# A change to a kernel

A Trainium2 kernel in raw Bass. Each change is traced through the code before it is run; then its result is given, and at the end why.

## The inputs

From the reference program:

~~~python
kernel_name = 'mk_gnn_preln_d4_gnn_r32_41ba97'
~~~

The reference program's inputs, by name, type and shape:

~~~text
x: float32 [3125, 128]
src: int32 [103125]
dst: int32 [103125]
edge_attr_64: float32 [103125, 64]
edge_type_100: int32 [103125]
L0_gnn_msg_w1: float32 [192, 128]
L0_gnn_msg_b1: float32 [128]
L0_gnn_msg_w2: float32 [128, 128]
L0_gnn_msg_b2: float32 [128]
L0_gnn_upd_w1: float32 [256, 128]
L0_gnn_upd_b1: float32 [128]
L0_gnn_upd_w2: float32 [128, 128]
L0_gnn_upd_b2: float32 [128]
L1_gnn_W: float32 [128, 128]
L1_gnn_attn: float32 [256]
L1_gnn_rel_emb: float32 [100, 1]
L2_gnn_W: float32 [128, 128]
L2_gnn_b: float32 [128]
L3_gnn_W_self: float32 [128, 128]
L3_gnn_b_self: float32 [128]
L3_gnn_W_neigh: float32 [128, 128]
L3_gnn_b_neigh: float32 [128]
~~~

## The kernel

This version passes the check below. Parts that the changes do not touch are left out, as marked.

~~~python
from contextlib import ExitStack
import concourse.bass as bass
# ... lines 3 to 8 stand in the diff
AX = mybir.AxisListType
ds = bass.ds
P = 128
D = 128
N = 3125
NT = -(-N // P)
NP = NT * P
NR = N - (NT - 1) * P
ED = 64
E = 103125
EC = -(-E // P)
ER = E - (P - 1) * EC
NREL = 100
BINS = NT * NT
ROW = 68
CH = 13
# ... lines 25 to 38 stand in the diff
    def __call__(self, ins):
        ins.then_inc(self.sem, 1)
        self.count += 1
        self.eng.wait_ge(self.sem, self.count if self.i is None else self.i * self.per + self.count)
# ... lines 43 to 48 left out
        self.count = self.base + total * self.per
        return done
def build(nc, x, src, dst, ea, et, w1, b1, w2, b2, u1, c1, u2, c2,
          W1, attn, rel, W2, bb2, Ws, bs, Wn, bn, out):
    sortd = nc.dram_tensor("sorted_rows", [TT * P, ROW], F32, kind=INTERNAL).ap()
    ar = nc.dram_tensor("count_matrices", [(NT + 1) * P * NT, 2 * P], F32, kind=INTERNAL).ap()
# ... lines 55 to 57 left out
    with ExitStack() as top:
        def tsb(name, shape, dt=F32):
            return top.enter_context(nc.sbuf_tensor(name, shape, dt))
        def sem(name):
            return top.enter_context(nc.semaphore(name))
        X = tsb("X", [P, NT, D])
        H = tsb("H", [P, NT, D])
        HT = tsb("HT", [P, NP])
        ident = tsb("ident", [P, P])
        iota128 = tsb("iota128", [P, P])
        stats = tsb("stats", [P, NT, 6])
        mv = tsb("mv", [P, NT, 2])
        rstd = tsb("rstd", [P, NT])
        nbias = tsb("nbias", [P, NT])
        eps = tsb("eps", [P, 1])
        ones = tsb("ones", [P, P])
        DEG = tsb("DEG", [P, NT])
        wl = {}
        for name in ("w1a", "w2", "u1a", "u1b", "u2", "W1", "W2", "WsT", "WnT"):
            wl[name] = tsb("sb_" + name, [P, P])
        w1b = tsb("sb_w1b", [ED, D])
        brow = {}
# ... lines 80 to 83 left out
        def msb(name, shape, dt=F32):
            return mid.enter_context(nc.sbuf_tensor(name, shape, dt))
        table = msb("table", [P, 4, TCOL])
# ... lines 87 to 136 stand in the diff
                def _(dve):
                    for c, (a, b) in enumerate(CUTS[0::2]):
                        nc.vector.tensor_copy(AGT[:, a:b], num[:, 2 * c, 0:b - a])
                @block.scalar
                def _(act):
                    for c, (a, b) in enumerate(CUTS[1::2]):
                        nc.scalar.activation(AGT[:, a:b], num[:, 2 * c + 1, 0:b - a], ACT.Copy)
        with ExitStack() as ctx:
            wraw = [ctx.enter_context(nc.sbuf_tensor("wraw%d" % k, [P, P], F32)) for k in range(2)]
            tp = ctx.enter_context(nc.psum_tensor("ld_tp", [P, 2, BANK], F32))
            s_ld = sem("loads")
            s_ms = sem("memsets")
            s_x = sem("x_padding")
            s_id = sem("identity")
            s_t = sem("w_transposed")
# ... lines 152 to 166 left out
            def _(pool):
                nc.gpsimd.iota(iota128[:], pattern=[[1, P]], base=0, channel_multiplier=0,
                               allow_small_or_imprecise_dtypes=True)
                nc.gpsimd.memset(ident[:], 0.0).then_inc(s_ms, 1)
                pool.wait_ge(s_ms, 1)
                nc.gpsimd.affine_select(out=ident[:], in_=ident[:], compare_op=ALU.not_equal, fill=1.0, base=0,
                                        pattern=[[-1, P]], channel_multiplier=1).then_inc(s_id, 1)
            @block.vector
            def _(dve):
                nc.vector.memset(X[:], 0.0).then_inc(s_x, 1)
# ... lines 177 to 179 left out
                for k, name in enumerate(("WsT", "WnT")):
                    dve.wait_ge(s_t, k + 1)
                    nc.vector.tensor_copy(wl[name][:], tp[:, k, 0:P])
            @block.tensor
            def _(pe):
                pe.wait_ge(s_id, 1)
# ... lines 186 to 192 stand in the diff
            raw = sb("raw", [P, 3, EC], I32)
            hi = sb("hi", [P, 2, EC], I32)
            lo = sb("lo", [P, 3, EC])
            tile = sb("tile", [P, 2, EC])
# ... lines 197 to 205 left out
            with ExitStack() as ctx:
                SUB = 62
                ohd = ctx.enter_context(nc.sbuf_tensor("ohd", [P, 2, SUB, NT], F16))
                ohs = ctx.enter_context(nc.sbuf_tensor("ohs", [P, 2, SUB, NT], F16))
# ... lines 210 to 212 left out
                cnt = ctx.enter_context(nc.sbuf_tensor("cnt", [NT, 8, NT], F32))
                cnti = ctx.enter_context(nc.sbuf_tensor("cnti", [NT, 2, NT], I32))
# ... lines 215 to 251 left out
                def _(act):
                    act.wait_ge(s_z, 2)
                    z = G * 2
                    sv = sortd.rearrange("(n p k) w -> n p (k w)", p=P, k=z)
                    with act.Fori(0, TT // z) as n:
                        act.dma_start(sv[ds(n, 1)].squeeze(0), zrow[:].rearrange("p k w -> p (k w)")).then_inc(s_zd, 16)
                    act.wait_ge(s_zd, 16 * (TT // z))
# ... lines 259 to 283 left out
                def _(dve):
# ... lines 285 to 296 left out
                    for n in range(EC // SUB):
# ... lines 298 to 304 left out
                        ins.then_inc(s_oh, 1)
                    dve.wait_ge(s_mm, EC // SUB)
                    link(nc.vector.tensor_copy(cnt[:, 0:2, :], hist[:, :, 0:NT]))
                    link(nc.vector.tensor_tensor(cnt[:, 2, :], cnt[:, 0, :], cnt[:, 1, :], ALU.add))
                    link(nc.vector.tensor_scalar(cnt[:, 2, :], cnt[:, 2, :], float(P - 1), float(P), ALU.add, ALU.max))
                    link(nc.vector.tensor_copy(cnti[:, 0, :], cnt[:, 2, :]))
# ... lines 311 to 322 stand in the diff
                        for j in range(TCOL):
                            link(nc.vector.tensor_scalar(junk[:], incb[:], kidx[:, k, j:j + 1], None, ALU.is_le,
                                                         ALU.add, accum_out=table[:, k, j:j + 1]))
                    link(nc.vector.tensor_tensor(table[:, 0, :], table[:, 0, :], table[:, 1, :], ALU.is_equal))
# ... lines 327 to 341 left out
                def _(pe):
                    for n in range(EC // SUB):
                        pe.wait_ge(s_oh, n + 1)
                        for c in range(SUB):
                            a = n * SUB + c
                            last = nc.tensor.matmul(hist[:, a % 2, 0:NT], ohs[:, n % 2, c, :], ohd[:, n % 2, c, :],
# ... lines 348 to 361 left out
                def _(pe):
                    for k in range(4):
                        last = nc.tensor.transpose(tp[:, k, :], table[:, k, :], ident[:])
                    last.then_inc(s_t, 1)
                @block.vector
                def _(dve):
                    dve.wait_ge(s_t, 1)
                    nc.vector.tensor_copy(tT[:], tp[:]).then_inc(s_c, 1)
                    dve.wait_ge(s_b, 80)
                    nc.vector.tensor_copy(tilei[:], tf[:])
# ... lines 372 to 380 left out
            with ExitStack() as ctx:
                rows = ctx.enter_context(nc.sbuf_tensor("rows", [P, 2, CH, ROW], F32))
# ... lines 383 to 406 left out
                    def load(i, h, first):
                        if not first:
                            sp.wait_ge(s_sc[h], i * (16 * CH))
                        c0 = (i * 2 + h) * CH
                        sp.dma_start(rows[0:P - 1, h, :, 0:ED],
                                     ea[0:(P - 1) * EC, :].rearrange("(p c) d -> p c d", c=EC)[:, ds(c0, CH), :]).then_inc(s_row[h], 16)
# ... lines 413 to 514 left out
                def _(pool):
                    def step(i):
                        for h in range(2):
# ... lines 518 to 520 left out
                            for c in range(CH):
                                pool.wait_ge(s_int, i * (2 * CH) + h * CH + c + 1)
                                pool.sem_inc(s_go, 1)
                                pool.indirect_dma_start(
                                    sortd, bass.IndirectOffsetOnAxis(ap=posi[:, h, c:c + 1], axis=0),
                                    rows[:, h, c, :], None).then_inc(s_sc[h], 16)
                    step(0)
                    with pool.Fori(1, NCH // 2) as i:
                        step(i)
                    for h in range(2):
                        pool.wait_ge(s_sc[h], 16 * CH * (NCH // 2))
# ... lines 532 to 711 stand in the diff
            AG = ctx.enter_context(nc.sbuf_tensor("AG", [P, NP], F32))
            Y2 = ctx.enter_context(nc.sbuf_tensor("Y2", [P, 2, BANK], F32))
            c02 = ctx.enter_context(nc.sbuf_tensor("c02", [P, 1], F32))
            tp = ctx.enter_context(nc.psum_tensor("u_tp", [P, 2, BANK], F32))
            tr = ctx.enter_context(nc.psum_tensor("u_tr", [1, 2, BANK], F32))
            mm = ctx.enter_context(nc.psum_tensor("u_mm", [P, 2, BANK], F32))
            po = ctx.enter_context(nc.psum_tensor("u_po", [P, 2, BANK], F32))
            s_t = sem("u_transposed")
            s_tc = sem("u_transposed_copied")
            s_a = sem("u_aggregate")
            s_ac = sem("u_aggregate_copied")
            s_h = sem("u_hidden")
            s_y = sem("u_hidden_02")
            s_hc = sem("u_hidden_done")
            s_o = sem("u_out")
            s_x = sem("u_x")
            s_c = sem("u_bias_02")
# ... lines 729 to 731 left out
            def _(pe):
                def turn(c):
# ... lines 734 to 748 left out
                def hidden(c):
                    a, b = CUTS[c]
                    nc.tensor.matmul(mm[:, 1, 0:b - a], wl["u1a"][:], HT[:, a:b], start=True, stop=False)
                    pe.wait_ge(s_ac, c + 1)
                    nc.tensor.matmul(mm[:, 1, 0:b - a], wl["u1b"][:], AG[:, a:b], start=False, stop=True).then_inc(s_h, 1)
# ... lines 754 to 769 left out
            def _(act):
                nc.scalar.activation(c02[:], c1col[:], ACT.Copy, scale=0.2).then_inc(s_c, 1)
                act.wait_ge(s_c, 1)
                for c, (a, b) in enumerate(CUTS):
# ... lines 774 to 776 left out
                    nc.scalar.activation(Y2[:, c % 2, 0:b - a], mm[:, 1, 0:b - a], ACT.Identity, scale=0.2,
                                         bias=c02[:, 0:1]).then_inc(s_y, 1)
            @block.vector
            def _(dve):
                def copy(c):
                    a, b = CUTS[c]
                    dve.wait_ge(s_t, c + 1)
                    nc.vector.tensor_copy(ST[:, a:b], tp[:, c % 2, 0:b - a])
                    nc.vector.tensor_copy(OD[:, a:b], tr[:, c % 2, 0:b - a]).then_inc(s_tc, 1)
                copy(0)
                for c, (a, b) in enumerate(CUTS):
                    if c + 1 < NC:
                        copy(c + 1)
                    dve.wait_ge(s_y, c + 1)
                    nc.vector.scalar_tensor_tensor(ST[:, a:b], mm[:, 1, 0:b - a], c1col[:, 0:1], Y2[:, c % 2, 0:b - a],
                                                   ALU.add, ALU.max).then_inc(s_hc, 1)
                    for t in range(a // P, b // P):
# ... lines 794 to 800 stand in the diff
            ss = lay.enter_context(nc.sbuf_tensor("ss", [P, 3, NT], F32))
            sd = lay.enter_context(nc.sbuf_tensor("sd", [P, NT], F32))
            mn = lay.enter_context(nc.sbuf_tensor("mn", [P, 2], F32))
            MX = lay.enter_context(nc.sbuf_tensor("MX", [P, NP], F32))
            DG = lay.enter_context(nc.sbuf_tensor("DG", [P, NP], F32))
            with ExitStack() as ctx:
                WT = ctx.enter_context(nc.sbuf_tensor("WT", [P, P], F32))
                at = ctx.enter_context(nc.sbuf_tensor("at", [P, 2], F32))
                wa = ctx.enter_context(nc.sbuf_tensor("wa", [P, 2], F32))
                m1 = ctx.enter_context(nc.sbuf_tensor("m1", [P, 1], F32))
                m2 = ctx.enter_context(nc.sbuf_tensor("m2", [1, 1], F32))
                tp = ctx.enter_context(nc.psum_tensor("s_tp", [P, BANK], F32))
                pw = ctx.enter_context(nc.psum_tensor("s_pw", [P, BANK], F32))
                pss = ctx.enter_context(nc.psum_tensor("s_pss", [P, BANK // 2, 2], F32))
                pt = ctx.enter_context(nc.psum_tensor("s_pt", [1, BANK], F32))
                pb = ctx.enter_context(nc.psum_tensor("s_pb", [P, BANK], F32))
# ... lines 817 to 819 left out
                s_ch = sem("a_chain")
                block = ctx.enter_context(nc.Block())
                @block.sync
                def _(sp):
                    with nc.allow_non_contiguous_dma(reason="the attention vector as two columns"):
                        sp.dma_start(at[:], attn.rearrange("(a d) -> d a", a=2)).then_inc(s_ld, 16)
                    sp.wait_ge(s_ld, 16)
# ... lines 827 to 871 left out
                    def load(s, h):
                        a, b = HALF[h]
                        sp.dma_start(ab[:, a:b, :], arv[ds(s, 1), :, a:b, 0:P].squeeze(0)).then_inc(s_ld[h], 16)
# ... lines 875 to 896 left out
                def _(pool):
                    def step(s, first):
                        for h, (a, b) in enumerate(HALF):
                            pool.wait_ge(s_ld[h], s * 16 + 16)
                            if not first:
                                pool.wait_ge(s_dg, s * 2 + h - 1)
                            nc.gpsimd.tensor_tensor(DGv[:, a:b, :], DGv[:, a:b, :], ab[:, a:b, :], ALU.add).then_inc(s_dg, 1)
                    step(0, True)
                    with pool.Fori(1, NT) as s:
                        step(s, False)
# ... lines 907 to 955 left out
                def _(sp):
                    sp.wait_ge(s_mc, 1)
                    sp.dma_start(nodes_row.rearrange("a (t p) -> (a t) p", p=P), dT[:]).then_inc(s_b, 16)
                    sp.wait_ge(s_b, 16)
                    sp.dma_start(RB[:].rearrange("p a n -> p (a n)"),
                                 nodes_row.rearrange("a n -> (a n)").partition_broadcast(P)).then_inc(s_b, 16)
                    sp.wait_ge(s_b, 32)
# ... lines 963 to 992 left out
                    def load(s, h):
                        a, b = HALF[h]
                        sp.dma_start(arb[:, a:b, :, :].rearrange("p q a d -> p (q a d)"),
                                     arv[ds(s, 1), :, a:b, :].squeeze(0).rearrange("p q c -> p (q c)")).then_inc(s_ld[h], 16)
# ... lines 997 to 1044 left out
                    def step(s, first):
                        for h, (a, b) in enumerate(HALF):
                            pool.wait_ge(s_ax, s * 2 + h + 1)
                            if not first:
                                pool.wait_ge(s_dn, s * 2 + h - 1)
                            nc.gpsimd.tensor_tensor(MXv[:, a:b, :], MXv[:, a:b, :], tmp2[:, a:b, :], ALU.add).then_inc(s_dn, 1)
# ... lines 1051 to 1073 left out
            with ExitStack() as ctx:
# ... lines 1075 to 1078 left out
                s_ch = sem("q_chain")
                s_o = sem("q_out")
                s_x = sem("q_x")
                block = ctx.enter_context(nc.Block())
                @block.tensor
                def _(pe):
                    for t in range(NT):
                        last = nc.tensor.matmul(pden[:, t:t + 1], MX[:, t * P:(t + 1) * P], ones[:, 0:1], start=True, stop=True)
                    last.then_inc(s_d, 1)
                    for t in range(NT):
                        if t >= 2:
                            pe.wait_ge(s_x, t - 1)
                        nc.tensor.matmul(po[:, t % 2, 0:D], DG[:, t * P:(t + 1) * P], wl["W1"][:], start=True, stop=True).then_inc(s_o, 1)
                @block.vector
                def _(dve):
                    link = Chain(dve, s_ch)
                    dve.wait_ge(s_d, 1)
                    link(nc.vector.tensor_scalar(rden[:], pden[:, 0:NT], 1e-30, None, ALU.max))
                    link(nc.vector.reciprocal(rden[:], rden[:]))
                    for t in range(NT):
# ... lines 1099 to 1105 stand in the diff
                ab = ctx.enter_context(nc.sbuf_tensor("ab" + tag, [P, R, NT, P], F32))
                hw = ctx.enter_context(nc.sbuf_tensor("hw" + tag, [P, R, D], F32))
                num = ctx.enter_context(nc.psum_tensor("num" + tag, [P, len(CUTS), BANK], F32))
                s_ld = [sem("g_load%d_" % r + tag) for r in range(R)]
                s_w = sem("g_stationary" + tag)
# ... lines 1111 to 1113 left out
                with nc.Block() as block:
                    @block.sync
                    def _(sp):
                        def load(s, r):
                            sp.dma_start(ab[:, r, :, :], arv[ds(s, 1), :, :, 0:P].squeeze(0)).then_inc(s_ld[r], 16)
# ... lines 1119 to 1154 left out
        with ExitStack() as lay:
# ... lines 1156 to 1164 left out
                def _(dve):
                    link = Chain(dve, s_ch)
                    link(nc.vector.tensor_scalar(dinv[:, 2, :], DEG[:], 1.0, None, ALU.add))
                    link(nc.vector.reciprocal(dinv[:, 1, :], dinv[:, 2, :]))
                    dve.wait_ge(s_a, 1)
                    nc.vector.reciprocal(dinv[:, 0, :], dinv[:, 2, :])
                @block.scalar
                def _(act):
                    act.wait_ge(s_ch, 2)
                    nc.scalar.activation(dinv[:, 2, :], dinv[:, 2, :], ACT.Sqrt).then_inc(s_a, 1)
                @block.sync
                def _(sp):
                    sp.dma_start(bbc[:], bb2.partition_broadcast(P)).then_inc(s_l, 16)
                    sp.wait_ge(s_l, 16)
            gather_product("2", dinv[:, 0, :], AGT)
            with ExitStack() as ctx:
# ... lines 1181 to 1194 left out
                def _(pe):
                    for t in range(NT):
                        if t >= 2:
                            pe.wait_ge(s_z, t - 1)
                        nc.tensor.matmul(pb[:, t % 2, 0:D], HT[:, t * P:(t + 1) * P], wl["W2"][:], start=True, stop=True)
                        nc.tensor.matmul(pa[:, t % 2, 0:D], AGT[:, t * P:(t + 1) * P], wl["W2"][:], start=True,
                                         stop=True).then_inc(s_p, 1)
                @block.scalar
                def _(act):
                    for t in range(NT):
# ... lines 1205 to 1207 left out
                        nc.scalar.activation(Y[:, t % 2, :], pb[:, t % 2, 0:D], ACT.Copy, scale=dinv[:, 1, t:t + 1]).then_inc(s_y, 1)
# ... lines 1209 to 1211 left out
                def _(dve):
                    link = Chain(dve, s_ch)
                    for t in range(NT):
                        dve.wait_ge(s_y, t + 1)
                        nc.vector.scalar_tensor_tensor(Z[:, t, :], pa[:, t % 2, 0:D], dinv[:, 0, t:t + 1], Y[:, t % 2, :],
                                                       ALU.mult, ALU.add).then_inc(s_z, 1)
# ... lines 1218 to 1221 left out
                    link(nc.vector.scalar_tensor_tensor(Q[:], Q[:], 2.0, Q[:], ALU.add, ALU.mult))
                    link(nc.vector.tensor_tensor(Z[:], Z[:], Q[:], ALU.mult))
                    link(nc.vector.tensor_scalar(Q[:], Q[:], 2.0, None, ALU.add))
# ... lines 1225 to 1231 stand in the diff
                Z = ctx.enter_context(nc.sbuf_tensor("Z3", [P, 2, D], F32))
                rdeg = ctx.enter_context(nc.sbuf_tensor("rdeg", [P, NT], F32))
                pa = ctx.enter_context(nc.psum_tensor("pa3", [P, 2, BANK], F32))
                pb = ctx.enter_context(nc.psum_tensor("pb3", [P, 2, BANK], F32))
                s_ch = sem("f_chain")
                s_r = sem("f_degree")
                s_p = sem("f_products")
                s_y = sem("f_neighbours")
                s_z = sem("f_sum")
                s_x = sem("f_x")
# ... lines 1242 to 1253 left out
                def _(act):
                    act.wait_ge(s_r, 1)
                    for t in range(NT):
                        act.wait_ge(s_p, t + 1)
                        if t >= 2:
                            act.wait_ge(s_z, t - 1)
                        nc.scalar.activation(Y[:, t % 2, :], pb[:, t % 2, 0:D], ACT.Copy, scale=rdeg[:, t:t + 1]).then_inc(s_y, 1)
# ... lines 1261 to 1298 left out
~~~

## The check

Each version is built for the chip and then run in the instruction-level simulator with its race detector on. The run must end, and the outputs must be finite and agree with the reference within bounds. A version can fail by a data race, a semaphore race, a deadlock, NaN or inf, wrong values, a read of memory that it has not written, or a refusal by the build. The simulator fills memory that was never written with NaN and refuses most reads of bytes that still belong to an earlier tile.

## Change 1, to the kernel above

~~~diff
--- before.py
+++ after.py
@@ -3,6 +3,7 @@
 from concourse import mybir
 F32 = mybir.dt.float32
 F16 = mybir.dt.float16
+BF16 = mybir.dt.bfloat16
 I32 = mybir.dt.int32
 ALU = mybir.AluOpType
 ACT = mybir.ActivationFunctionType
@@ -25,14 +26,17 @@
 NCH = EC // CH
 assert EC % (2 * CH) == 0
 G = 4
-STEPS = -(-(EC + BINS) // G)
-TT = STEPS * G
+RING = 4
+LOOPS = -(-(EC + BINS + NT * (G - 1)) // (G * RING))
+TT = LOOPS * RING * G
 TCOL = -(-TT // P)
 DUMMY = NT * P * NT
 EPS = 1e-5
 BANK = 512
 CUTS = [(a, min(a + BANK, NP)) for a in range(0, NP, BANK)]
 INTERNAL = "Internal"
+def back(i, k, n):
+    return (i + (k - n) // RING if (k - n) // RING else i), (k - n) % RING
 class Chain:
     def __init__(self, eng, sem):
         self.eng, self.sem, self.count, self.i, self.per = eng, sem, 0, None, 0
@@ -87,50 +91,47 @@
         tilei = msb("tilei", [1, 3, TT], I32)
         keep = msb("keep", [P, TT])
         S = msb("S", [P, NT + 1, D + 1])
-        def layernorm(tag, weights=None):
+        s_ln = {name: sem("ln_" + name) for name in ("stats", "root", "h", "turned", "copied", "chain")}
+        NQ = -(-NT // 4)
+        def layernorm(r):
             with ExitStack() as ctx:
-                tp = ctx.enter_context(nc.psum_tensor("ln_tp" + tag, [P, 2, BANK], F32))
-                s_st = sem("ln_stats" + tag)
-                s_var = sem("ln_var" + tag)
-                s_h = sem("ln_h" + tag)
-                s_t = sem("ln_t" + tag)
-                s_c = sem("ln_c" + tag)
-                s_ch = sem("ln_chain" + tag)
+                tp = ctx.enter_context(nc.psum_tensor("ln_tp%d" % r, [P, 2, BANK], F32))
                 block = ctx.enter_context(nc.Block())
                 @block.vector
                 def _(dve):
-                    link = Chain(dve, s_ch)
+                    link = Chain(dve, s_ln["chain"])
+                    link.count = 2 * r
                     for t in range(NT):
                         last = nc.vector.bn_stats(stats[:, t, :], X[:, t, :])
                     link(last)
                     for t in range(NT):
                         last = nc.vector.bn_aggr(mv[:, t, :], stats[:, t, :])
-                    last.then_inc(s_st, 1)
-                    dve.wait_ge(s_var, 1)
+                    last.then_inc(s_ln["stats"], 1)
+                    dve.wait_ge(s_ln["root"], r + 1)
                     link(nc.vector.reciprocal(rstd[:], rstd[:]))
                     nc.vector.scalar_tensor_tensor(nbias[:], mv[:, :, 0], -1.0, rstd[:],
-                                                   ALU.mult, ALU.mult).then_inc(s_st, 1)
-                    for g in range(0, NT, 4):
-                        k = min(4, NT - g)
-                        dve.wait_ge(s_t, g // 4 + 1)
-                        nc.vector.tensor_copy(HT[:, g * P:(g + k) * P], tp[:, g // 4 % 2, 0:k * P]).then_inc(s_c, 1)
+                                                   ALU.mult, ALU.mult).then_inc(s_ln["stats"], 1)
+                    for g in range(NQ):
+                        k = min(4, NT - 4 * g)
+                        dve.wait_ge(s_ln["turned"], r * NQ + g + 1)
+                        nc.vector.tensor_copy(HT[:, 4 * g * P:(4 * g + k) * P], tp[:, g % 2, 0:k * P]).then_inc(s_ln["copied"], 1)
                 @block.scalar
                 def _(act):
-                    act.wait_ge(s_st, 1)
-                    nc.scalar.activation(rstd[:], mv[:, :, 1], ACT.Sqrt, bias=eps[:, 0:1]).then_inc(s_var, 1)
-                    act.wait_ge(s_st, 2)
+                    act.wait_ge(s_ln["stats"], 2 * r + 1)
+                    nc.scalar.activation(rstd[:], mv[:, :, 1], ACT.Sqrt, bias=eps[:, 0:1]).then_inc(s_ln["root"], 1)
+                    act.wait_ge(s_ln["stats"], 2 * r + 2)
                     for t in range(NT):
                         nc.scalar.activation(H[:, t, :], X[:, t, :], ACT.Relu, bias=nbias[:, t:t + 1],
-                                             scale=rstd[:, t:t + 1]).then_inc(s_h, 1)
+                                             scale=rstd[:, t:t + 1]).then_inc(s_ln["h"], 1)
                 @block.tensor
                 def _(pe):
                     for t in range(NT):
-                        pe.wait_ge(s_h, t + 1)
+                        pe.wait_ge(s_ln["h"], r * NT + t + 1)
                         if t % 4 == 0 and t >= 8:
-                            pe.wait_ge(s_c, t // 4 - 1)
+                            pe.wait_ge(s_ln["copied"], r * NQ + t // 4 - 1)
                         last = nc.tensor.transpose(tp[:, t // 4 % 2, (t % 4) * P:(t % 4 + 1) * P], H[:, t, :], ident[:])
                         if t % 4 == 3 or t == NT - 1:
-                            last.then_inc(s_t, 1)
+                            last.then_inc(s_ln["turned"], 1)
         def evacuate(tag, num, AGT):
             with nc.Block() as block:
                 @block.vector
@@ -186,7 +187,7 @@
                 pe.wait_ge(s_ld, 16 * 19)
                 for k in range(2):
                     nc.tensor.transpose(tp[:, k, 0:P], wraw[k][:], ident[:]).then_inc(s_t, 1)
-        layernorm("0")
+        layernorm(0)
         with ExitStack() as srt:
             def sb(name, shape, dt=F32):
                 return srt.enter_context(nc.sbuf_tensor(name, shape, dt))
@@ -311,12 +312,16 @@
                     link(nc.vector.tensor_single_scalar(cnti[:, 1, :], cnti[:, 0, :], 7, ALU.logical_shift_right))
                     link(nc.vector.tensor_copy(cnt[:, 2, :], cnti[:, 1, :]))
                     link(nc.vector.tensor_tensor_scan(cnt[:, 3, :], ones[0:NT, 0:NT], cnt[:, 2, :], 0.0, ALU.mult, ALU.add))
-                    nc.vector.tensor_copy(cnt[:, 7, 0:1], cnt[:, 3, NT - 1:NT]).then_inc(s_rt, 1)
+                    link(nc.vector.tensor_scalar(cnt[:, 7, 2:3], cnt[:, 3, NT - 1:NT], float(G - 1), None, ALU.add))
+                    link(nc.vector.tensor_copy(cnti[:, 0, 0:1], cnt[:, 7, 2:3]))
+                    link(nc.vector.tensor_single_scalar(cnti[:, 1, 0:1], cnti[:, 0, 0:1], -G, ALU.bitwise_and))
+                    nc.vector.tensor_copy(cnt[:, 7, 0:1], cnti[:, 1, 0:1]).then_inc(s_rt, 1)
                     dve.wait_ge(s_pre, 1)
                     link(nc.vector.tensor_copy(cnt[:, 7, 1:2], pre[:, 0:1]))
                     link(nc.vector.tensor_scalar(cnt[:, 6, :], cnt[:, 3, :], cnt[:, 7, 1:2], None, ALU.add))
                     link(nc.vector.tensor_tensor(cnt[:, 3, :], cnt[:, 6, :], cnt[:, 2, :], ALU.subtract))
                     link(nc.vector.tensor_scalar(cnt[:, 4, :], cnt[:, 3, :], float(P), None, ALU.mult))
+                    link(nc.vector.tensor_tensor(cnt[:, 6, NT - 1:NT], cnt[:, 7, 0:1], cnt[:, 7, 1:2], ALU.add))
                     nc.vector.tensor_tensor(cnt[:, 5, :], cnt[:, 4, :], cnt[:, 0, :], ALU.add).then_inc(s_st, 1)
                     dve.wait_ge(s_bo, 80)
                     for k in range(3):
@@ -532,180 +537,259 @@
         with ExitStack() as ctx:
             def sb(name, shape, dt=F32):
                 return ctx.enter_context(nc.sbuf_tensor(name, shape, dt))
-            NB = 2
-            PN = sb("PN", [P, NT + 1, D])
-            rt = sb("rt", [P, NB, G, ROW])
-            mov = sb("mov", [P, 4, 3 * P + 1])
-            ohs = sb("ohs_e", [P, 4, P])
-            eT = sb("eT", [ED, 4, P])
-            dT = sb("dT", [P, 4, P])
-            y02 = sb("y02", [P, 4, P])
-            acc = sb("acc", [P, 4, 2 * P])
-            pq = ctx.enter_context(nc.psum_tensor("pq", [P, 2, 4, P], F32))
-            px = ctx.enter_context(nc.psum_tensor("px", [P, 2, BANK], F32))
-            pm = ctx.enter_context(nc.psum_tensor("pm", [P, 2, BANK], F32))
+            def pb(name, shape, dt=F32):
+                return ctx.enter_context(nc.psum_tensor(name, shape, dt))
+            PN = sb("PN", [P, NT + 1, 3, D], BF16)
+            pr = sb("pr", [P, 2, 2, D])
+            iota16 = sb("iota16", [P, P], BF16)
+            ident16 = sb("ident16", [P, P], BF16)
+            rt = sb("rt", [P, RING, G, ROW])
+            ohd = sb("ohd_e", [P, RING, G, P], BF16)
+            ohw = sb("ohw_e", [P, RING, G, P])
+            ohs = sb("ohs_e", [P, RING, G, P])
+            ohs16 = sb("ohs16_e", [P, RING, G, P], BF16)
+            dT = sb("dT", [P, 2, G, P], BF16)
+            eT = sb("eT", [ED, 2, G, P])
+            y02 = sb("y02", [P, 2, G, P])
+            hid = sb("hid", [P, 2, G, D + 1])
+            acc = sb("acc", [P, G, 2 * P])
+            pdt = pb("pdt", [P, 2 * G, P], BF16)
+            pet = pb("pet", [P, G, P])
+            px = pb("px", [P, 2, G, P])
+            pm = pb("pm", [P, 2, 2, 2 * P])
+            ps = pb("ps", [P, 2, BANK])
             s_pn = sem("e_pn")
             s_pc = sem("e_pn_copied")
-            s_rt = [sem("e_rows_a"), sem("e_rows_b")]
-            s_oh = sem("e_onehots")
-            s_tp = sem("e_transposed")
-            s_tc = sem("e_transposes_copied")
+            s_pr = sem("e_pn_parts")
+            s_k = sem("e_constants")
+            s_rt = [sem("e_rows%d" % r) for r in range(RING)]
+            s_od = sem("e_dst_onehots")
+            s_os = sem("e_src_onehots")
+            s_o16 = sem("e_src_onehots16")
+            s_td = sem("e_dst_turned")
+            s_te = sem("e_features_turned")
+            s_cd = sem("e_dst_copied")
+            s_ce = sem("e_features_copied")
             s_x = sem("e_hidden")
             s_y = sem("e_hidden_02")
             s_g = sem("e_leaky")
-            s_m = sem("e_products")
+            s_m = sem("e_pair_products")
             s_acc = sem("e_accumulated")
-            s_w = [sem("e_written%d" % k) for k in range(4)]
-            s_one = sem("e_ones")
-            s_sa = sem("e_sums")
+            s_sp = sem("e_group_sums")
+            s_sa = sem("e_sums_added")
+            s_w = [sem("e_written%d" % k) for k in range(G)]
+            s_ro = sem("e_rows_out")
+            s_go = sem("e_pool_passed")
             block = ctx.enter_context(nc.Block())
-            assert STEPS % NB == 0
-            LOOPS = STEPS // NB
-            K = NB * G
             sv = sortd.rearrange("(n j p) w -> n p j w", p=P, j=G)
+            GROUPS = LOOPS * RING
             @block.sync
             def _(sp):
-                def load(n, b):
-                    sp.dma_start(rt[:, b, :, :], sv[ds(n, 1)].squeeze(0)).then_inc(s_rt[b], 16)
-                def step(i, last):
-                    for k in range(K):
-                        n = i * K + k
-                        row = nc.sync.value_load(tilei[0:1, 2, ds(n, 1)], min_val=0, max_val=DUMMY + 3)
-                        sp.wait_ge(s_acc, n + 1)
-                        sp.dma_start(ar[ds(row, P, NT), :], acc[:, k % 4, :]).then_inc(s_w[k % 4], 16)
-                        if k % G == G - 1 and not last:
-                            load(i * NB + NB + k // G, k // G)
-                for b in range(NB):
-                    load(b, b)
+                def load(n, r):
+                    sp.dma_start(rt[:, r, :, :], sv[ds(n, 1)].squeeze(0)).then_inc(s_rt[r], 16)
+                def step(i, k, more):
+                    n = i * RING + k
+                    rows = [nc.sync.value_load(tilei[0:1, 2, ds(n * G + j, 1)], min_val=0, max_val=DUMMY + 3) for j in range(G)]
+                    for j in range(G):
+                        sp.wait_ge(s_acc, n * G + j + 1)
+                        sp.dma_start(ar[ds(rows[j], P, NT), :], acc[:, j, :]).then_inc(s_w[j], 16)
+                    if more:
+                        sp.wait_ge(s_ro, n + 1)
+                        load(n + RING, k)
+                for r in range(RING):
+                    load(r, r)
                 with sp.Fori(0, LOOPS - 1) as i:
-                    step(i, False)
-                step(LOOPS - 1, True)
-                for k in range(4):
-                    sp.wait_ge(s_w[k], 16 * TT // 4)
+                    for k in range(RING):
+                        step(i, k, True)
+                for k in range(RING):
+                    step(LOOPS - 1, k, False)
+                for k in range(G):
+                    sp.wait_ge(s_w[k], 16 * TT // G)
+            @block.gpsimd
+            def _(pool):
+                def step(i, k, first):
+                    n = i * RING + k
+                    pool.wait_ge(s_rt[k], i * 16 + 16)
+                    if not first:
+                        pool.wait_ge(s_sp, n - RING + 1)
+                        pool.wait_ge(s_o16, n - RING + 1)
+                    pool.sem_inc(s_go, 1)
+                    for j in range(G):
+                        last = nc.gpsimd.tensor_scalar(ohs[:, k, j, :], iota128[:], rt[:, k, j, ED + 1:ED + 2], None, ALU.is_equal)
+                    last.then_inc(s_os, 1)
+                    pool.wait_ge(s_os, n + 1)
+                    pool.sem_inc(s_ro, 1)
+                for k in range(RING):
+                    step(0, k, True)
+                with pool.Fori(1, LOOPS) as i:
+                    for k in range(RING):
+                        step(i, k, False)
             @block.scalar
             def _(act):
-                def step(i, first):
-                    for k in range(K):
-                        n = i * K + k
-                        act.wait_ge(s_tp, n + 1)
-                        if not (first and k < 4):
-                            act.wait_ge(s_x, n - 3)
-                        nc.scalar.activation(dT[:, k % 4, :], pq[:, k % 2, 0, :], ACT.Copy)
-                        nc.scalar.activation(eT[:, k % 4, :], pq[0:ED, k % 2, 1, :], ACT.Copy).then_inc(s_tc, 1)
-                        if first and k == 0:
-                            continue
-                        half(i, k - 1)
-                def half(i, k):
-                    n = i * K + k
+                def copies(i, k, first):
+                    n = i * RING + k
+                    if not (first and k < 2):
+                        act.wait_ge(s_x, n - 1)
+                    act.wait_ge(s_td, n + 1)
+                    nc.scalar.activation(dT[:, k % 2, :, :], pdt[:, 0:G, :], ACT.Copy).then_inc(s_cd, 1)
+                    act.wait_ge(s_te, n + 1)
+                    nc.scalar.activation(eT[:, k % 2, :, :], pet[0:ED, :, :], ACT.Copy).then_inc(s_ce, 1)
+                    if not first:
+                        act.wait_ge(s_m, 2 * (n - RING) + 2)
+                    act.wait_ge(s_os, n + 1)
+                    nc.scalar.activation(ohs16[:, k, :, :], ohs[:, k, :, :], ACT.Copy).then_inc(s_o16, 1)
+                def scaled(i, k, first):
+                    n = i * RING + k
                     act.wait_ge(s_x, n + 1)
-                    nc.scalar.activation(y02[:, k % 4, :], px[:, k % 2, 0:D], ACT.Copy, scale=0.2).then_inc(s_y, 1)
-                step(0, True)
+                    if not (first and k < 2):
+                        act.wait_ge(s_g, n - 1)
+                    nc.scalar.activation(y02[:, k % 2, :, :], px[:, k % 2, :, :], ACT.Copy, scale=0.2).then_inc(s_y, 1)
+                def step(i, k, first):
+                    copies(i, k, first)
+                    if not (first and k < 1):
+                        scaled(i, k - 1, first)
+                for k in range(RING):
+                    step(0, k, True)
                 with act.Fori(1, LOOPS) as i:
-                    step(i, False)
-                half(LOOPS - 1, K - 1)
+                    for k in range(RING):
+                        step(i, k, False)
+                scaled(LOOPS - 1, RING - 1, False)
             @block.tensor
             def _(pe):
                 for t in range(NT):
                     if t >= 2:
                         pe.wait_ge(s_pc, t - 1)
-                    nc.tensor.matmul(px[:, t % 2, 0:D], HT[:, t * P:(t + 1) * P], wl["w1a"][:], start=True, stop=False)
-                    nc.tensor.matmul(px[:, t % 2, 0:D], ones[0:1, :], brow["b1"][:], start=False, stop=True).then_inc(s_pn, 1)
-                pe.wait_ge(s_pc, NT + 1)
-                def transposes(i, k, first):
-                    n = i * K + k
-                    pe.wait_ge(s_oh, n + 1)
-                    if not (first and k < 2):
-                        pe.wait_ge(s_tc, n - 1)
-                    nc.tensor.transpose(pq[:, k % 2, 0, :], mov[:, k % 4, D + 1:2 * D + 1], ident[:])
-                    nc.tensor.transpose(pq[0:ED, k % 2, 1, :], rt[:, k // G, k % G, 0:ED], ident[:]).then_inc(s_tp, 1)
-                def hidden(i, k, dt, first):
-                    n = i * K + k
-                    pe.wait_ge(s_tc, n + 1)
+                    nc.tensor.matmul(px[:, t % 2, 0, :], HT[:, t * P:(t + 1) * P], wl["w1a"][:], start=True, stop=False)
+                    nc.tensor.matmul(px[:, t % 2, 0, :], ones[0:1, :], brow["b1"][:], start=False, stop=True).then_inc(s_pn, 1)
+                pe.wait_ge(s_k, 1)
+                def turn(i, k, first):
+                    n = i * RING + k
+                    pe.wait_ge(s_od, n + 1)
+                    if not (first and k < 1):
+                        pe.wait_ge(s_ce, n)
+                        pe.wait_ge(s_cd, n)
+                    for j in range(G):
+                        last = nc.tensor.transpose(pdt[:, j, :], ohd[:, k, j, :], ident16[:])
+                    last.then_inc(s_td, 1)
+                    for j in range(G):
+                        last = nc.tensor.transpose(pet[0:ED, j, :], rt[:, k, j, 0:ED], ident[:])
+                    last.then_inc(s_te, 1)
+                def hidden(i, k, first):
+                    n = i * RING + k
+                    dt = [nc.tensor.value_load(tilei[0:1, 0, ds(n * G + j, 1)], min_val=0, max_val=NT) for j in range(G)]
+                    pe.wait_ge(s_cd, n + 1)
+                    pe.wait_ge(s_ce, n + 1)
                     if not (first and k < 2):
                         pe.wait_ge(s_g, n - 1)
-                    nc.tensor.matmul(px[:, k % 2, 0:D], eT[:, k % 4, :], w1b[:], start=True, stop=False)
-                    nc.tensor.matmul(px[:, k % 2, 0:D], dT[:, k % 4, :], PN[:, ds(dt, 1), :].rearrange("p a d -> p (a d)"),
-                                     start=False, stop=True).then_inc(s_x, 1)
+                    for j in range(G):
+                        nc.tensor.matmul(px[:, k % 2, j, :], eT[:, k % 2, j, :], w1b[:],
+                                         start=True, stop=False)
+                        for part in range(3):
+                            last = nc.tensor.matmul(px[:, k % 2, j, :], dT[:, k % 2, j, :],
+                                                    PN[:, ds(dt[j], 1), part, :].squeeze(1), start=False, stop=(part == 2))
+                    last.then_inc(s_x, 1)
                 def products(i, k, first):
-                    n = i * K + k
+                    n = i * RING + k
                     pe.wait_ge(s_g, n + 1)
+                    pe.wait_ge(s_o16, n + 1)
                     if not (first and k < 2):
-                        pe.wait_ge(s_acc, n - 1)
-                    nc.tensor.matmul(pm[:, k % 2, 0:3 * P + 1], ohs[:, k % 4, :], mov[:, k % 4, :], start=True,
-                                     stop=True).then_inc(s_m, 1)
-                def step(i, first):
-                    for k in range(K):
-                        transposes(i, k, first)
-                        if not (first and k < 1):
-                            kk = k - 1
-                            dt = nc.tensor.value_load(tilei[0:1, 0, ds(i * K + kk, 1)], min_val=0, max_val=NT)
-                            hidden(i, kk, dt, first)
-                        if not (first and k < 2):
-                            products(i, k - 2, first)
-                step(0, True)
+                        pe.wait_ge(s_sa, n - 1)
+                    for j in range(G):
+                        q = j // 2
+                        if j % 2 == 0 and not (first and k < 1):
+                            pe.wait_ge(s_acc, (n - 1) * G + 2 * q + 2)
+                        nc.tensor.matmul(pm[:, q, j % 2, 0:P], ohs16[:, k, j, :], ohd[:, k, j, :], start=True, stop=True)
+                        last = nc.tensor.matmul(pm[:, q, j % 2, P:2 * P], ohs[:, k, j, :], ohw[:, k, j, :], start=True, stop=True)
+                        if j % 2:
+                            last.then_inc(s_m, 1)
+                    for j in range(G):
+                        last = nc.tensor.matmul(ps[:, k % 2, 0:D + 1], ohs[:, k, j, :], hid[:, k % 2, j, :],
+                                                start=(j == 0), stop=(j == G - 1))
+                    last.then_inc(s_sp, 1)
+                def step(i, k, first):
+                    turn(i, k, first)
+                    if not (first and k < 1):
+                        hidden(*back(i, k, 1), first)
+                    if not (first and k < 2):
+                        products(*back(i, k, 2), first)
+                for k in range(RING):
+                    step(0, k, True)
                 with pe.Fori(1, LOOPS) as i:
-                    step(i, False)
-                dt = nc.tensor.value_load(tilei[0:1, 0, TT - 1:TT], min_val=0, max_val=NT)
-                hidden(LOOPS - 1, K - 1, dt, False)
-                products(LOOPS - 1, K - 2, False)
-                products(LOOPS - 1, K - 1, False)
+                    for k in range(RING):
+                        step(i, k, False)
+                hidden(LOOPS - 1, RING - 1, False)
+                products(LOOPS - 1, RING - 2, False)
+                products(LOOPS - 1, RING - 1, False)
             @block.vector
             def _(dve):
+                nc.vector.tensor_copy(iota16[:], iota128[:])
+                nc.vector.tensor_copy(ident16[:], ident[:])
+                nc.vector.memset(acc[:], 0.0)
+                nc.vector.memset(hid[:], 1.0)
+                link = Chain(dve, s_pr)
                 for t in range(NT):
                     dve.wait_ge(s_pn, t + 1)
-                    nc.vector.tensor_copy(PN[:, t, :], px[:, t % 2, 0:D]).then_inc(s_pc, 1)
-                nc.vector.memset(PN[:, NT, :], 0.0).then_inc(s_pc, 1)
-                nc.vector.memset(acc[:], 0.0).then_inc(s_one, 1)
-                nc.vector.memset(mov[:], 1.0).then_inc(s_one, 1)
-                dve.wait_ge(s_one, 2)
+                    v = px[:, t % 2, 0, :]
+                    link(nc.vector.tensor_copy(PN[:, t, 0, :], v))
+                    link(nc.vector.tensor_tensor(pr[:, t % 2, 0, :], v, PN[:, t, 0, :], ALU.subtract))
+                    nc.vector.tensor_copy(PN[:, t, 1, :], pr[:, t % 2, 0, :]).then_inc(s_pc, 1)
+                    dve.wait_ge(s_pc, t + 1)
+                    nc.vector.tensor_tensor(PN[:, t, 2, :], pr[:, t % 2, 0, :], PN[:, t, 1, :], ALU.subtract)
+                link(nc.vector.memset(PN[:, NT, :, :], 0.0))
+                dve.drain().then_inc(s_k, 1)
+                dve.wait_ge(s_k, 1)
                 def onehots(i, k, first):
-                    n = i * K + k
-                    if k % G == 0:
-                        dve.wait_ge(s_rt[k // G], i * 16 + 16)
-                    if not (first and k < 4):
-                        dve.wait_ge(s_m, n - 3)
-                    r = rt[:, k // G, k % G, :]
-                    nc.vector.tensor_scalar(ohs[:, k % 4, :], iota128[:], r[:, ED + 1:ED + 2], None, ALU.is_equal)
-                    nc.vector.tensor_scalar(mov[:, k % 4, 2 * D + 1:3 * D + 1], iota128[:], r[:, ED:ED + 1],
-                                            r[:, ED + 2:ED + 3], ALU.is_equal, ALU.mult)
-                    nc.vector.tensor_scalar(mov[:, k % 4, D + 1:2 * D + 1], iota128[:], r[:, ED:ED + 1], None,
-                                            ALU.is_equal).then_inc(s_oh, 1)
+                    n = i * RING + k
+                    dve.wait_ge(s_rt[k], i * 16 + 16)
+                    if not first:
+                        dve.wait_ge(s_m, 2 * (n - RING) + 2)
+                    for j in range(G):
+                        last = nc.vector.tensor_scalar(ohd[:, k, j, :], iota16[:], rt[:, k, j, ED:ED + 1], None, ALU.is_equal)
+                    last.then_inc(s_od, 1)
+                    for j in range(G):
+                        nc.vector.tensor_scalar(ohw[:, k, j, :], iota128[:], rt[:, k, j, ED:ED + 1],
+                                                rt[:, k, j, ED + 2:ED + 3], ALU.is_equal, ALU.mult)
                 def leaky(i, k):
-                    n = i * K + k
+                    n = i * RING + k
                     dve.wait_ge(s_y, n + 1)
-                    nc.vector.tensor_tensor(mov[:, k % 4, 0:D], px[:, k % 2, 0:D], y02[:, k % 4, :], ALU.max).then_inc(s_g, 1)
-                def collect(i, k, st, first):
-                    n = i * K + k
-                    dve.wait_ge(s_m, n + 1)
-                    Sv = S[:, ds(st, 1), :].rearrange("p a d -> p (a d)")
+                    nc.vector.tensor_tensor(hid[:, k % 2, :, 0:D], px[:, k % 2, :, :], y02[:, k % 2, :, :], ALU.max).then_inc(s_g, 1)
+                def collect(i, k, first):
+                    n = i * RING + k
+                    st = nc.vector.value_load(tilei[0:1, 1, ds(n * G, 1)], min_val=0, max_val=NT)
+                    for j in range(G):
+                        if j % 2 == 0:
+                            dve.wait_ge(s_m, 2 * n + j // 2 + 1)
+                        if not (first and k < 1):
+                            dve.wait_ge(s_w[j], n * 16)
+                        if not (first and k < 1 and j < 1):
+                            dve.wait_ge(s_acc, n * G + j)
+                        at = n * G + j
+                        nc.vector.scalar_tensor_tensor(acc[:, j, :], acc[:, (j - 1) % G, :],
+                                                       keep[:, at:at + 1] if isinstance(at, int) else keep[:, ds(at, 1)],
+                                                       pm[:, j // 2, j % 2, :], ALU.mult, ALU.add).then_inc(s_acc, 1)
+                    dve.wait_ge(s_sp, n + 1)
                     if not (first and k < 1):
                         dve.wait_ge(s_sa, n)
-                    nc.vector.tensor_tensor(Sv, Sv, pm[:, k % 2, 0:D + 1], ALU.add).then_inc(s_sa, 1)
-                    if not (first and k < 4):
-                        dve.wait_ge(s_w[k % 4], i * 32 + (k // 4) * 16)
+                    Sv = S[:, ds(st, 1), :].squeeze(1)
+                    nc.vector.tensor_tensor(Sv, Sv, ps[:, k % 2, 0:D + 1], ALU.add).then_inc(s_sa, 1)
+                def step(i, k, first, last):
+                    if not last:
+                        onehots(*back(i, k, -1), first and k + 1 < RING)
                     if not (first and k < 1):
-                        dve.wait_ge(s_acc, n)
-                    nc.vector.scalar_tensor_tensor(acc[:, k % 4, :], acc[:, (k - 1) % 4, :], keep_at(i, k),
-                                                   pm[:, k % 2, D + 1:3 * D + 1], ALU.mult, ALU.add).then_inc(s_acc, 1)
-                def keep_at(i, k):
-                    n = i * K + k
-                    return keep[:, n:n + 1] if isinstance(n, int) else keep[:, ds(n, 1)]
-                def step(i, first):
-                    for k in range(K):
-                        onehots(i, k, first)
-                        if not (first and k < 2):
-                            leaky(i, k - 2)
-                        if not (first and k < 3):
-                            st = nc.vector.value_load(tilei[0:1, 1, ds(i * K + k - 3, 1)], min_val=0, max_val=NT)
-                            collect(i, k - 3, st, first)
-                step(0, True)
-                with dve.Fori(1, LOOPS) as i:
-                    step(i, False)
-                for k in (K - 2, K - 1):
-                    leaky(LOOPS - 1, k)
-                for k in (K - 3, K - 2, K - 1):
-                    st = nc.vector.value_load(tilei[0:1, 1, TT - K + k:TT - K + k + 1], min_val=0, max_val=NT)
-                    collect(LOOPS - 1, k, st, False)
+                        leaky(*back(i, k, 1))
+                    if not (first and k < 2):
+                        collect(*back(i, k, 2), first)
+                onehots(0, 0, True)
+                for k in range(RING):
+                    step(0, k, True, False)
+                with dve.Fori(1, LOOPS - 1) as i:
+                    for k in range(RING):
+                        step(i, k, False, False)
+                for k in range(RING):
+                    step(LOOPS - 1, k, False, k == RING - 1)
+                leaky(LOOPS - 1, RING - 1)
+                collect(LOOPS - 1, RING - 2, False)
+                collect(LOOPS - 1, RING - 1, False)
         with ExitStack() as ctx:
             ST = ctx.enter_context(nc.sbuf_tensor("ST", [P, NP], F32))
             OD = ctx.enter_context(nc.sbuf_tensor("OD", [1, NP], F32))
@@ -794,7 +878,7 @@
                         dve.wait_ge(s_o, t + 1)
                         nc.vector.tensor_tensor(X[:, t, :], X[:, t, :], po[:, t % 2, 0:D], ALU.add).then_inc(s_x, 1)
         mid.close()
-        layernorm("1")
+        layernorm(1)
         arv = ar.rearrange("(s p q) c -> s p q c", p=P, q=NT)
         HALF = [(0, 12), (12, NT)]
         with ExitStack() as lay:
@@ -1099,7 +1183,7 @@
                         dve.wait_ge(s_o, t + 1)
                         nc.vector.scalar_tensor_tensor(X[:, t, :], po[:, t % 2, 0:D], rden[:, t:t + 1], X[:, t, :],
                                                        ALU.mult, ALU.add).then_inc(s_x, 1)
-        layernorm("2")
+        layernorm(2)
         def gather_product(tag, scale, AGT):
             with ExitStack() as ctx:
                 R = 5
@@ -1225,7 +1309,7 @@
                     link(nc.vector.reciprocal(Q[:], Q[:]))
                     link(nc.vector.tensor_tensor(Z[:], Z[:], Q[:], ALU.mult))
                     nc.vector.tensor_tensor(X[:], X[:], Z[:], ALU.add)
-            layernorm("3")
+            layernorm(3)
             gather_product("3", None, AGT)
             with ExitStack() as ctx:
                 Y = ctx.enter_context(nc.sbuf_tensor("Y3", [P, 2, D], F32))
~~~

### Trace

1. Hunks in order.
- `BF16` is added.
- `STEPS`/`TT` become `LOOPS`/`TT` with `RING = 4`, and `back` is added.
- `layernorm(r)` shares six semaphores over four calls, on running counts.
- The sort block rounds `cnt[:, 7, 0:1]` up to a multiple of G and writes `cnt[:, 6, NT-1]`.
- The edge block is rewritten in groups of four tiles: PN is three bf16 parts, Pool makes `ohs`, ACT makes `ohs16`. PSUM holds `pdt, pet, px, pm, ps`.
- The call sites become `layernorm(1)`, `(2)`, `(3)`.

2. Constants. EC = 806, BINS = 625, NT = 25. `EC + BINS + NT*3` = 1506, over 16 gives LOOPS = 95, so TT = 1520, 380 groups and TCOL = 12. Every bin has at least one tile, so the real tiles number at most 805 + 625 + 75 = 1505 < 1520. The zeroing loop uses z = 8, and 1520/8 = 190 exactly. Closed.

3. Layernorm counts. Per call: "chain" 2 (`link(last)`, `link(reciprocal)`), "stats" 2, "root" 1, "h" 25, and "turned" at t = 3, 7, ..., 23 and 24, which is 7 = NQ; "copied" is 7. For r = 1, `link.count = 2` makes the first link wait for 3. PE at t = 8 waits for 7+1 copies, so bank 0 is free. At r = 3, g = 6 waits for 28 = 4*7. The counts agree.

4. Alignment in the sort. Total 27: +3 = 30, and 30 & -4 = 28. Each link waits, and the final copy carries `s_rt`, so `pre` sums padded totals. `cnt[:, 3]` is rebuilt from `cnt[:, 6]` before the last column of 6 is overwritten, and `s_st` fires later. Does a group ever mix source tiles? Each start is a sum of multiples of 4, so no. One `st` at `tilei[..., n*G]` serves the whole group. The immediate -4 is an integer on int32, in the style of the neighbouring shift by 7; the Trainium skill gives bitwise immediates as raw 32-bit patterns. How the builder encodes a negative one is not printed, so a small doubt remains.

5. Space. PSUM: `pdt` 8*128*2 = 2048 B, one bank; `pet` one; `px` two; `pm` 2*2*256*4 = 4096 B, two; `ps` two. Total eight, which fits exactly. SBUF for the new block is about 70 KB beside about 90 KB of long-lived tensors, well under the limit. Semaphores: 28 replace 18 here, while layernorm drops from 24 to 6.

6. Prologue. PE fills `px[:, t % 2, 0]` after `s_pc >= t-1`. DVE reads `px` twice, each read linked before the increment of `s_pc`. `PN[:, t, 2, :]` is written after `wait_ge(s_pc, t + 1)` and carries no increment. Who orders it before PE's reads? The linked memset and `drain().then_inc(s_k, 1)` follow it, and PE waits for `s_k`. `pr[:, t%2]` is rewritten two trips later, with linked instructions of the same queue between. `ident16`, `iota16`, `acc` and the ones column of `hid` are also before `s_k`.

7. Operand legality. The `pdt` transposes are bf16 in, bf16 identity, bf16 out, with 128 columns at 256-byte offsets, so each pair fills an aligned word. ACT reading bf16 PSUM is allowed. Pool touches only `iota128`, `rt` and `ohs`, all SBUF. Every matmul has equal dtypes on both sides, such as `eT`/`w1b` fp32, `dT`/`PN` bf16, `ohs16`/`ohd` bf16, `ohs`/`ohw` and `ohs`/`hid` fp32.

8. Start flags inside shared banks. `px[:, b, j]` starts four groups in one bank, one after another. Does the start at j = 1 spoil j = 0? The Trainium skill's PSUM page says the bits are cleared, not the data, and group j = 0 has already stopped. In `pm` every matmul is a lone start/stop. `ps` has its own bank and starts only at j = 0. Closed.

9. PSUM reuse. `turn(n)` waits for `s_cd` and `s_ce >= n`, so copies 0..n-1 are done. `hidden(n)` waits for `s_g >= n-1`, so `leaky(n-2)` has left bank n%2, and ACT read it earlier through `s_y`. `products(n)` for bank q waits for `s_acc >= 4(n-1)+2q+2`: at n = 1, q = 0 that is 2, tiles 0 and 1 of group 0. `collect` waits for `s_m >= 2n+j//2+1`, after both tiles of that bank. `ps` waits for `s_sa >= n-1`. No two engines meet in one bank.

10. SBUF rings. The `rt` slot is read by DVE, Pool and PE. SP reloads it after the `s_acc` of tile 4n+3, which follows DVE's one-hots and PE's transposes, and after `s_ro >= n+1` from Pool. `ohs` waits for `s_sp` and `s_o16 >= n-3`. `ohs16`, `ohd` and `ohw` wait for `s_m >= 2(n-4)+2`, the last pair product of group n-4. `ohw` is written after the `s_od` increment: can PE read it early? `products` waits for `s_g >= n+1`, and `leaky(n)` is later on the DVE queue. `y02` waits for `s_g >= n-1`; `dT` and `eT` wait for `s_x >= n-1`.

11. `hid` is the least guarded. `leaky(n)` waits only for `s_y`, while the `ps` matmuls of n-2 read the same half. In step n+1 `leaky(n)` runs; in step n `collect(n-2)` already waited for `s_sp >= n-1`, which is those matmuls' last. For n = 2: step 2 ran `collect(0)` with `s_sp >= 1`, then step 3 writes half 0. It is ordered.

12. `acc` and DRAM. `collect(n)` slot j waits for `s_w[j] >= 16n`, all n earlier writes, so one DMA per slot is in flight. The last slot count is 16*380, equal to `16 * TT // G`. The DMA and the next tile only both read `acc[:, j]`. The largest dummy row is 80003 + 127*25 = 83178 < 83200. `S` is guarded by `s_sa >= n`.

13. Loop ends. `back(i,0,1)` = (i-1,3); `back(i,3,-1)` = (i+1,0). At step (0,3) DVE makes one-hots (1,0), waiting for `s_rt[0] >= 32` and `s_m >= 2`. The load needs `s_acc >= 4`, given at step 2 by `collect(0)`, and `s_ro >= 1`. `products(0)` needs `leaky(0)`, done at step 1. So no cycle. Middle trip, step n: `collect(n-2)` needs PE step n, which needs `onehots(n)` (DVE step n-1), `leaky(n-2)` (step n-1) and copies(n-1); ACT copies(n) need only `products(n-4)`. End: DVE stops one-hots at group 379, then runs `leaky(94,3)` and collects (94,2) and (94,3); PE and ACT drain 379 as well. `s_rt[k]` cannot take its next increment before both waiters have passed.

14. Values. `acc` columns stay unweighted then weighted. Three bf16 parts carry about 24 bits of PN, and the bf16 one-hots are exact. Padding tiles hold the same zeroed rows as partly filled tiles did. The zero row's contents are left out.

15. Weighing. No step leaves a fault. The riskiest new access is the write of `hid` in `leaky`, closed by `dve.wait_ge(s_sp, n + 1)` in the earlier `collect`. What remains is the builder: the negative immediate and more `value_load` registers per loop body. The forecast is a pass.

Verdict before the run: it passes the check (chance of passing: 81 in 100).

### Result

The version passed the check.

## Why change 1 passed

A near version failed with a data race:

~~~text
RaceCondition: Single-core race (core 0)
WRITE(ohs_e) without proper synchronization with prior op READ(ohs_e) which is PE instruction #4181, but this WRITE is only synchronized with PE instructions through #4180.
Prior Instruction I-4096 :  PE Matmult out=[dt.float32@ps_set:[[1024, 128], [1, 129]]] in=[dt.float32@hid_set:[[1032, 128], [1, 129]], dt.float32@ohs_e_set:[[2048, 128], [1, 128]]] start_tensor_calc=True stop_tensor_calc=False tile_size=(128, 128) tile_position=(0, 0) 
[cut]
~~~

From that version to this one:

~~~diff
--- before.py
+++ after.py
@@ -612,5 +612,5 @@
                     pool.wait_ge(s_rt[k], i * 16 + 16)
                     if not first:
-                        pool.wait_ge(s_m, 2 * (n - RING) + 2)
+                        pool.wait_ge(s_sp, n - RING + 1)
                         pool.wait_ge(s_o16, n - RING + 1)
                     pool.sem_inc(s_go, 1)
~~~

The place most easily broken is Pool's rewrite of an `ohs` ring slot. Each slot has three kinds of reader: ACT's copy into `ohs16`, PE's `pm` products against `ohw`, and, last on PE, the four matmuls `nc.tensor.matmul(ps[:, k % 2, 0:D + 1], ohs[:, k, j, :], hid[:, k % 2, j, :], ...)`. `s_m` is incremented on the pair products, before those four; `s_sp` is incremented on the last of them. Pool's `pool.wait_ge(s_sp, n - RING + 1)` therefore covers every PE read of the group four earlier, since the Trainium skill's TensorE page states that MATMULs complete in program order, and `s_o16` covers ACT.

The near version waited for `s_m`. Its message names a read with `out=` in `ps_set` and `in=` in `hid_set` and `ohs_e_set`, `start_tensor_calc=True`: the j = 0 matmul of the `ps` loop, #4181, with the Pool write ordered only through #4180, likely the last pair product. The `s_rt` wait gives no help: SP's reload follows `s_acc`, which also rests on `s_m`. The deciding rule, that a semaphore covers only work up to the instruction carrying it, comes from the message and the code. The near version on a chip: not run.

The trace in hindsight. The forecast was right. Step 10 decided it with "`ohs` waits for `s_sp` and `s_o16 >= n-3`", a correct count, though it never said that the `ps` matmuls are the last readers of `ohs` or that `s_m` would fall short; step 15 named `hid` as the riskiest instead.

Step 13 is false in "ACT copies(n) need only `products(n-4)`": `copies` also waits for `s_x` at n - 1 and for `s_td`, `s_te` and `s_os` at n + 1. No cycle follows, since `turn(n)` opens PE's step.

Step 5's long-lived total and step 14's zero rows rest partly on left-out lines. The pass settles for the build and simulator the doubts over the -4 immediate and the `value_load` registers.

To carry over. When a ring buffer's writer waits on another engine's semaphore, list every reader of the slot and check that the waits prove each one's last read complete, as an increment on that read or, for a compute read, on a later compute instruction of its engine does, and one on an earlier product of the same group does not.
